# A change to a kernel

A Trainium2 kernel in raw Bass. Each change is traced through the code before it is run; then its result is given, and at the end why.

## The inputs

The reference program's inputs, by name, type and shape:

~~~text
L0_attn_x: float32 [4, 512, 128]
L0_attn_w_qkv: float32 [128, 384]
L0_attn_w_proj: float32 [128, 128]
L0_ffn_Wg: float32 [8, 128, 128]
L0_ffn_Wu: float32 [8, 128, 128]
L0_ffn_Wd: float32 [8, 128, 128]
L0_ffn_Wr: float32 [128, 8]
L0_ffn_temperature: float32 [1]
L1_attn_Wq: float32 [128, 128]
L1_attn_bq: float32 [128]
L1_attn_Wk: float32 [128, 128]
L1_attn_bk: float32 [128]
L1_attn_Wv: float32 [128, 128]
L1_attn_bv: float32 [128]
L1_attn_Wo: float32 [128, 128]
L1_attn_bo: float32 [128]
L1_ffn_router_w: float32 [32, 128]
L1_ffn_router_bias: float32 [32]
L1_ffn_gate_w: float32 [32, 128, 128]
L1_ffn_up_w: float32 [32, 128, 128]
L1_ffn_down_w: float32 [32, 128, 128]
L1_ffn_sgate_w: float32 [512, 128]
L1_ffn_sup_w: float32 [512, 128]
L1_ffn_sdown_w: float32 [128, 512]
~~~

## The kernel

This version passes the check below. Parts that the changes do not touch are left out, as marked.

~~~python
import math
from contextlib import ExitStack
import numpy as np
import concourse.bass as bass
from concourse import mybir
F32 = mybir.dt.float32
F32R = mybir.dt.float32r
U32 = mybir.dt.uint32
I32 = mybir.dt.int32
ALU = mybir.AluOpType
ACT = mybir.ActivationFunctionType
AX = mybir.AxisListType.X
P = 128
class Signal:
    def __init__(self, sem, step=1):
        self.sem, self.step, self.base = sem, step, 0
        self.inc = sem, step
    def __call__(self, n):
        return self.sem, self.base + n * self.step
    def ends(self, n):
        self.base += n * self.step
def build(nc, a, out):
    B, S, D = a["x"].shape
    T = B * S
    NT = T // P
    TB = S // P
    GW = 4 * P
    NG = T // GW
    PE, DVE, SCL, POOL, SP = nc.tensor, nc.vector, nc.scalar, nc.gpsimd, nc.sync
    with ExitStack() as ctx:
        def sb(name, shape, dt=F32, scope=ctx):
            return scope.enter_context(nc.sbuf_tensor(name, shape, dt))
        def signal(name, step=1):
            return Signal(ctx.enter_context(nc.semaphore(name)), step)
        banks = ctx.enter_context(nc.psum_tensor("banks", [P, 8, 512], F32))
        bank = [banks[:, n, :] for n in range(8)]
# ... lines 37 to 39 left out
        xn = rows_x[:, :, 0:D]
        xnT = sb("xnT", [P, T])
        ident = sb("ident", [P, P])
        ident2 = sb("ident2", [P, 64])
        headmask = sb("headmask", [P, 16])
# ... lines 45 to 47 left out
        ones, before = sb("ones", [P, P]), sb("before", [P, P])
# ... lines 49 to 75 left out
        wproj = load_small("wproj", [D, D], a["wproj"])
# ... lines 77 to 82 left out
        def constants():
# ... lines 84 to 114 left out
            for n in range(2):
                POOL.affine_select(out=upto[:, 32 * n:32 * n + 32], in_=ones[0:32, 0:32], compare_op=ALU.is_ge, fill=0.0,
                                   base=-n, pattern=[[1, 32]], channel_multiplier=-1).then_inc(*pool_const.inc)
# ... lines 118 to 132 left out
        def DV(instruction):
            instruction.then_inc(*dve_chain.inc)
            links["dve"] += 1
            DVE.wait_ge(*dve_chain(links["dve"]))
        def PO(instruction):
            instruction.then_inc(*pool_chain.inc)
            links["pool"] += 1
            POOL.wait_ge(*pool_chain(links["pool"]))
# ... lines 141 to 148 left out
        class Norm:
# ... lines 150 to 179 left out
            def copy(self, g):
                SCL.wait_ge(*self.transposed(g))
                SCL.copy(xnT[:, g * GW:(g + 1) * GW], bank[6][:, :]).then_inc(*xT_ready.inc)
# ... lines 183 to 187 left out
        x_high, x_low = sb("x_high", [P, T], F32R), sb("x_low", [P, T], F32R)
# ... lines 189 to 191 left out
                self.high, self.low = (sb(f"w_{n}{name}", [P, 2, P], F32R, scope) for n in ("high", "low"))
        kept = [Expert(f"{n}") for n in range(4)]
# ... lines 194 to 204 left out
        r_home = sb("r_home", [P, 4, NT, 32])
# ... lines 206 to 210 left out
        class FFN0:
            E = 8
# ... lines 213 to 278 left out
        NE, TOPK, SHARED = 32, 4, 4
        ROWS = P // 2
        PAIRS_OF_TILES = (T * TOPK // ROWS + NE) // 2
        QUADS = PAIRS_OF_TILES // 4
        SLOT, GOAL_WEIGHT, WEIGHT = slice(D, D + TOPK), slice(D + TOPK, ROW), slice(D + 2 * TOPK, ROW)
# ... lines 284 to 291 stand in the diff
            loaded = signal("routed_loaded", 16)
            w, scratch = sb("routed_w", [P, NE, 3 * P]), sb("routed_scratch", [P, 64 * P])
        routed = Routed()
        def parts_of(flat):
            taken = [0]
            def part(*shape):
                start = taken[0]
                taken[0] += math.prod(shape)
                piece = flat[:, start:taken[0]]
                return piece if len(shape) == 1 else piece.rearrange("p (a b) -> p a b", b=shape[1])
            return part
# ... lines 303 to 321 left out
        class Sorted:
# ... lines 323 to 344 left out
            def scalar_split(self, g):
                cols = slice(g * GW, (g + 1) * GW)
# ... lines 347 to 411 left out
            def vector_low(self, g):
                cols = slice(g * GW, (g + 1) * GW)
                DVE.wait_ge(*x_high_ready(self.splits + g + 1))
                DVE.tensor_tensor(x_low[:, cols], xnT[:, cols], x_high[:, cols], ALU.subtract).then_inc(*sorted_low_ready.inc)
            def tensor_logits(self, g):
# ... lines 417 to 421 left out
                for t in range(4):
                    cols = slice((4 * g + t) * P, (4 * g + t + 1) * P)
# ... lines 424 to 563 left out
                def sync_engine():
                    def load_rows(q):
                        for h in range(2):
                            SP.load(sp_register[8 * h:8 * h + 8], table[0:1, 1, h, 4 * q:4 * q + 8])
                    SP.wait_ge(*table_ready(1))
                    load_rows(0)
                    SP.wait_ge(*down_done(self.steps))
                    SP.wait_ge(*dispatched(4 * TOPK * NG))
                    for q in range(QUADS):
                        if q > 2:
                            SP.wait_ge(*quad(tT_mm, q - 3))
                            SP.wait_ge(*goal_ready(q - 2))
                        if q > 0 and q % 2 == 0:
                            load_rows(q)
                        for i in range(4):
                            for h in range(2):
                                row = SP.snap(sp_register[8 * h + 4 * (q % 2) + i], min_val=0, max_val=NE * T - ROWS)
                                SP.dma_start(tile[q % 3][ROWS * h:ROWS * h + ROWS, i, :], sorted_rows[bass.ds(row, ROWS), :]).then_inc(
                                    *(head_loaded if q == 0 and i > 1 else tile_loaded[q % 3]).inc)
                        if q == 3 and self.another:
                            load_experts(kept, a["ffn1_w"][0:4, :, :, :], 0)
                    for p in range(6):
                        SP.wait_ge(*returned[p](4 * len(range(p, QUADS, 6))))
                    for g in range(NG):
                        SP.dma_start(back[g].rearrange("p t n d -> p t (n d)"),
                                     expert_rows[g * TOPK * GW:(g + 1) * TOPK * GW, :].rearrange("(t p n) d -> p t (n d)", p=P, n=TOPK)
                                     ).then_inc(*back_loaded[g].inc)
# ... lines 591 to 884 left out
        def ffn0(updated, outer, norm, srt=None, following=None):
# ... lines 886 to 919 left out
            def sync_engine():
                if not first:
                    SP.wait_ge(*updated[-1])
                load_experts(fresh[0:4], a["ffn0_w"][known:known + 4, :, :, :], 0)
                if first:
                    load_x(2)
                    load_x(3)
                load_experts(fresh[4:8], a["ffn0_w"][4:8, :, :, :] if first else a["ffn1_w"][0:4, :, :, :], 1)
                if srt:
                    for c in range(8):
                        SP.dma_start(routed.w[:, 4 * c:4 * c + 4, :], a["ffn1_w"][4 + 4 * c:8 + 4 * c, :, :, :]
                                     .rearrange("e k c n -> k e (c n)")).then_inc(*routed.loaded.inc)
# ... lines 932 to 1015 left out
            def vector_engine():
                def split(g):
                    cols = slice(g * GW, (g + 1) * GW)
# ... lines 1019 to 1085 left out
            def tensor_engine():
                def gate_up(s):
# ... lines 1088 to 1090 left out
                    q, cols = s % 2, slice(g * GW, (g + 1) * GW)
# ... lines 1092 to 1157 left out
        H, HD, M = 16, 8, 64
        NK = H // 2
        R = S // M
        HALF = [slice(0, 64), slice(64, P)]
        res_done = signal("res_done")
        q_mm, k_mm, v_mm = signal("q_mm"), signal("k_mm"), signal("v_mm")
        q_ready, k_ready, v_ready = signal("q_ready"), signal("k_ready"), signal("v_ready")
        def attn0(updated, scope, norm):
            def own(name, shape):
# ... lines 1167 to 1180 stand in the diff
            K = [in_low(NK, M) for b in range(B)]
            KT = in_low(NK, M)
            E1 = [in_down(H * M) for p in range(2)]
            E1T = [own(f"E1T_{p}", [P, NK, P]) for p in range(2)]
# ... lines 1185 to 1221 stand in the diff
            bankY = bank[7], bank[6], bank[4], bank[5]
            bankW = bank[3], bank[5], bank[6], bank[7]
            def product(b):
                return banks[:, 2 * b:2 * b + 2, :].rearrange("p g (k c) -> p (g k) c", c=P)
# ... lines 1226 to 1232 left out
            def slot(i):
                return bank[4 + (i + i // 4) % 2]
            def slot_free(i):
                return yT_ready(i // 4) if i % 4 == 1 else e3t_ready(i - 2 + (i % 4 == 0))
# ... lines 1237 to 1253 stand in the diff
                    if b == 2:
                        norm.copy(NG - 1)
                    cols = slice(b * S, (b + 1) * S)
                    SCL.wait_ge(*q_mm(b + 1))
                    SCL.mul(qT[:, cols], bank[3 * (b % 2)][:, :], HD ** -0.5).then_inc(*q_ready.inc)
                    SCL.wait_ge(*v_mm(b + 1))
                    SCL.copy(v_sb[:, b * TB:(b + 1) * TB, :], bank[3 * (b % 2) + 2][:, :].rearrange("p (j d) -> p j d", d=D)).then_inc(*v_ready.inc)
# ... lines 1261 to 1267 left out
                def kernel2(n):
                    b, step = divmod(n, 4)
                    if step == 0 and b < B:
                        SCL.wait_ge(*k2_sub(b + 1))
                        SCL.activation(K[b][:, :, :], K[b][:, :, :], ACT.Exp).then_inc(*k2_exp.inc)
                    elif step == 2 and b < B:
# ... lines 1274 to 1276 left out
                        SCL.copy(KT[:, :, :], pv(bank[6])).then_inc(*KT_ready.inc)
                def evict3(i):
                    if not by_dve(i):
# ... lines 1280 to 1282 left out
                        SCL.copy(E3T[i % 8], slot(i)[:, :]).then_inc(*t3_act.inc)
                def evict_yT(q):
                    SCL.wait_ge(*yT_mm(q + 1))
                    SCL.copy(yT[:, q, :], bank[4 + q % 2][:, 0:P]).then_inc(*yT_ready.inc)
                for n in range(NI // 2 + 3):
# ... lines 1288 to 1293 left out
                    if 0 < n <= NI // 2:
                        evict3(2 * n - 2)
                        evict3(2 * n - 1)
                SCL.wait_ge(*y_ready(B))
# ... lines 1298 to 1332 stand in the diff
                def evict_k(b):
                    DVE.wait_ge(*k_mm(b + 1))
                    DVE.tensor_copy(kT[:, b * S:(b + 1) * S], bank[3 * (b % 2) + 1][:, :]).then_inc(*k_ready.inc)
                def sums(b, src, lm, ready):
                    DVE.wait_ge(*ready(b + 1))
                    return DVE.tensor_reduce(out=lm[:, b, :], in_=src[:, b * S:(b + 1) * S].rearrange("p (m r) -> p m r", r=R),
                                             axis=AX, op=ALU.add)
                def q_landmarks(b):
                    sums(b, qT, qlm, q_ready)
                def k_landmarks(b):
                    sums(b, kT, klm, k_ready).then_inc(*lm_sum.inc)
                    DVE.wait_ge(*lm_sum(b + 1))
                    for lm in (qlm, klm):
                        last = DVE.tensor_scalar(lm[:, b, :], lm[:, b, :], 1.0 / R, None, ALU.mult)
                    last.then_inc(*lm_ready.inc)
                def by_heads(b, half):
                    DVE.wait_ge(*lm_ready(b + 1))
# ... lines 1350 to 1352 left out
                    if half:
                        last.then_inc(*QB_ready.inc)
# ... lines 1355 to 1368 left out
                DVE.wait_ge(*attn0_const(1))
# ... lines 1370 to 1373 left out
                def kernel2(n):
# ... lines 1375 to 1386 left out
                    elif step == 1:
# ... lines 1388 to 1390 left out
                        DVE.tensor_tensor(kc[:, :, :], kc[:, :, :], m8(s2[:, :]), ALU.mult).then_inc(*k2_ready.inc)
                    elif step == 2:
                        DVE.wait_ge(*ksum_mm(b + 1))
                        DV(DVE.tensor_reduce(out=rden[:, b, :], in_=pv(bank2), axis=AX, op=ALU.max))
                        DVE.reciprocal(rden[:, b, :], rden[:, b, :]).then_inc(*rden_ready.inc)
                def evict3(i):
                    if by_dve(i):
# ... lines 1398 to 1400 left out
                        DVE.tensor_copy(E3T[i % 8], slot(i)[:, :]).then_inc(*t3_dve.inc)
# ... lines 1402 to 1417 left out
                DVE.wait_ge(*e3_ready(NI))
                DV(DVE.reciprocal(s3[:, :, :], s3[:, :, :]))
                for b in range(B):
                    DVE.wait_ge(*y_mm(b + 1))
                    for j in range(2):
                        yj = bankY[b][:, j * P:(j + 1) * P].rearrange("p (g j h d) -> p g j h d", j=2, h=2, d=HD)
                        for h, r in enumerate(HALF):
                            last = DVE.tensor_tensor(A[b][r, j:NK:2, M:TC], yj[r, :, j, h, :],
                                                     s3[r, b, j:NK:2].unsqueeze(2).broadcast_to([64, 4, HD]), ALU.mult)
                    last.then_inc(*y_ready.inc)
# ... lines 1428 to 1491 stand in the diff
                    cols = slice(b * S, (b + 1) * S)
                    bq, bk, bv = (bank[3 * (b % 2) + n] for n in range(3))
                    PE.wait_ge(*norm.ready(b))
                    if b == 1:
# ... lines 1496 to 1499 left out
                    if b > 1:
                        PE.wait_ge(*q_ready(b - 1))
                        PE.wait_ge(*k_ready(b - 1))
                        PE.wait_ge(*v_ready(b - 1))
                    PE.matmul(bq[:, :], wqkv[:, 0:D], xnT[:, cols], start=True, stop=True).then_inc(*q_mm.inc)
                    PE.matmul(bk[:, :], wqkv[:, D:2 * D], xnT[:, cols], start=True, stop=True).then_inc(*k_mm.inc)
# ... lines 1506 to 1510 left out
                PE.wait_ge(*q_ready(B))
                PE.wait_ge(*k_ready(B))
                PE.wait_ge(*v_ready(B))
                def scores3(i):
                    b, k, rows = item(i)
                    if i % NK == 0:
                        PE.wait_ge(*QB_ready(b + 1))
                    if i > 3:
                        PE.wait_ge(*e3_ready(i - 3))
                    PE.matmul(bank[i % 4][:, :], Qp(b, k)[rows], kT[rows, b * S:(b + 1) * S], start=True, stop=True).then_inc(*s3_mm.inc)
# ... lines 1521 to 1554 left out
                def values3(q):
                    PE.wait_ge(*e3t_ready(4 * q + 2))
                    PE.wait_ge(*e3t_ready(4 * q + 3))
                    for j in range(TB):
                        for i in range(4 * q, 4 * q + 4):
                            b, k, rows = item(i)
# ... lines 1561 to 1582 left out
                def times(b, X, cols, done):
                    for k in range(NK):
                        for r in HALF:
                            c = k % 4 * P
# ... lines 1587 to 1680 stand in the diff
            def own(name, shape):
                return sb(name, shape, F32, inner)
            NW = 2 * S // P - 1
            HALVES = [range(0, NW, 2), range(1, NW, 2)]
# ... lines 1685 to 1691 left out
            qT, kT = ([own(f"{n}{p}", [P, S]) for p in range(2)] for n in ("qT1", "kT1"))
# ... lines 1693 to 1695 left out
            done = [res_done(b + 1) for b in range(B)]
# ... lines 1697 to 1784 left out
            def vector_engine():
# ... lines 1786 to 1788 left out
                def maximum(b, h):
                    k = len(HALVES[h])
                    DVE.wait_ge(*sc_mm(2 * b + h + 1))
                    DVE.tensor_reduce(out=mw[:, b, WA * h:WA * h + k], in_=bank[h][:, 0:k * P].rearrange("p (w c) -> p w c", c=P),
                                      axis=AX, op=ALU.max, negate=True).then_inc(*mw_ready.inc)
# ... lines 1794 to 1799 left out
                def residual(b):
                    xs = x[:, b * TB:(b + 1) * TB, :]
                    DVE.wait_ge(*po_mm(b + 1))
                    DVE.tensor_tensor(xs, bank[6][:, :].rearrange("p (j d) -> p j d", d=D), xs, ALU.add).then_inc(*res_done.inc)
# ... lines 1804 to 1854 left out
            def tensor_engine():
# ... lines 1856 to 1897 left out
                def output(b):
                    PE.wait_ge(*(norm.ready(b + 1) if b + 1 < B else srt.norm.ready(b - 1)))
                    PE.matmul(bank[6][:, :], ones[:, :], bo_row[:, :].unsqueeze(1).broadcast_to([P, TB, D]), start=True, stop=False,
                              skip_group_check=True)
                    PE.wait_ge(*oT_ready(b + 1))
                    for j in range(TB):
                        last = PE.matmul(bank[6][:, j * P:(j + 1) * P], oT[b % 2][:, j * P:(j + 1) * P], wo1[:, :], start=False,
                                         stop=j == TB - 1, skip_group_check=True)
                    last.then_inc(*po_mm.inc)
# ... lines 1907 to 1961 left out
            for signal_of_b in (q_mm, k_mm, q_ready, k_ready, res_done):
                signal_of_b.ends(B)
            for signal_of_half in (v_mm, v_ready):
                signal_of_half.ends(2 * B)
# ... lines 1966 to 1972 stand in the diff
            one = Sorted("0", scope, norms[3], NG, 32, 3, 9, True)
            ffn0(updated, scope, norms[2], srt=one)
        with ExitStack() as scope:
            two = Sorted("1", scope, norms[5], 0, 0, 0, 0, False)
            attn1(one, scope, norms[4], two)
        stored = signal("stored", 16)
        o = out.rearrange("b (t p) d -> p (b t) d", p=P)
        for g in range(NG):
            two.vector_sum(g)
            SP.wait_ge(*two.combined[g])
            SP.dma_start(o[:, 4 * g:4 * g + 4, :], x[:, 4 * g:4 * g + 4, :]).then_inc(*stored.inc)
        SP.wait_ge(*stored(NG))
_X = "x wqkv wproj Wr temp WrT rbias Wq Wk Wv Wo bq bk bv bo ffn0_w ffn1_w".split()
def kernel(**inputs):
# ... lines 1987 to 1992 left out
    rows = lambda w: w.reshape(4, P, w.shape[1])
# ... lines 1994 to 2015 left out
~~~

## The check

Each version is built for the chip and then run in the instruction-level simulator with its race detector on. The run must end, and the outputs must be finite and agree with the reference within bounds. A version can fail by a data race, a semaphore race, a deadlock, NaN or inf, wrong values, a read of memory that it has not written, or a refusal by the build. The simulator fills memory that was never written with NaN and refuses most reads of bytes that still belong to an earlier tile.

## Change 1, to the kernel above

~~~diff
--- before.py
+++ after.py
@@ -284,8 +284,8 @@
         sorted_rows = nc.dram_tensor("sorted_rows", (NE * T, ROW), F32, kind="Internal").ap()
         expert_rows = nc.dram_tensor("expert_rows", (TOPK * T + 4 * QUADS * P, D), F32, kind="Internal").ap()
         zeroed = signal("zeroed", 16)
-        def clear_sorted_rows():
-            for c in range(NE * T // (16 * P)):
+        def clear_sorted_rows(chunks):
+            for c in chunks:
                 SP.dma_start(sorted_rows[c * 16 * P:(c + 1) * 16 * P, :].rearrange("(p r) w -> p r w", r=16),
                              zeros[:, :].unsqueeze(1).broadcast_to([P, 16, ROW])).then_inc(*zeroed.inc)
         class Routed:
@@ -1167,14 +1167,21 @@
                 return sb(name, shape, F32, scope)
             in_high, in_low, in_down = (parts_of(flat) for flat in (
                 routed.scratch[:, :], routed.w[:, 0:20, :].rearrange("p e c -> p (e c)"), routed.w[:, 20:NE, :].rearrange("p e c -> p (e c)")))
-            qT, kT = own("qT", [P, T]), in_high(T)
+            qT, kT = r_home[:, :, :, :].rearrange("p a t e -> p (a t e)"), in_high(T)
             v_sb = in_high(NT, D)
             klm, qlm = in_low(B, M), in_low(B, M)
-            QB, KB = in_high(B, H * M), own("KB", [P, B, H * M])
-            m1 = [own(f"m1_{p}", [P, NK]) for p in range(2)]
-            r1 = own("r1", [P, NK, 2])
+            QB = in_high(B, H * M)
+            GH, STACK = 32, 96
+            NG4, MAXROWS = P // GH, slice(STACK, STACK + H)
+            qS = sb("qS", [STACK + H, NG4, T], F32R, scope)
+            KS = [home[0:STACK + H, n * H * M:(n + 1) * H * M] for home in (x_high, x_low) for n in range(2)]
+            KL = [kept[b].w[0:STACK, 0:2, :].rearrange("p c n -> p (c n)") for b in range(B)]
+            k_high, k_low = xn[:, 0:2, :], xn[:, 2:4, :]
+            hm4 = own("hm4", [STACK, 4])
+            mrow = own("mrow", [P, 4, P])
             E3 = sg + hT
-            yT = own("yT", [P, 2 * B, P])
+            yT = xnT[:, 0:2 * B * P].rearrange("p (n c) -> p n c", c=P)
+            svT = [xnT[:, (2 + p) * GW:(3 + p) * GW] for p in range(2)]
             PAIRS = (0, 2, 4, 6, 1, 3, 5, 7)
             m3, s3 = own("m3", [P, B, NK]), own("s3", [P, B, NK])
             m2, s2, rden = own("m2", [P, NK]), own("s2", [P, NK]), own("rden", [P, B, NK])
@@ -1185,37 +1192,59 @@
             TC = M + HD
             A, Q = ([in_low(NK, TC) for b in range(B)] for n in ("A", "Q"))
             y = [A[b][:, :, M:TC] for b in range(B)]
-            A_part = [in_down(NK, M) for b in range(B)]
+            staged = [in_down(GW) for n in range(4)]
+            A_part = [t.rearrange("p (k m) -> p k m", m=M) for t in staged]
+            staged = [t.bitcast(F32R) for t in staged]
             y_part = [own(f"y_part{b}", [P, NK, HD]) for b in range(B)]
             E3T = [half for e in [t[:, :, :].rearrange("p k c -> p (k c)") for t in E1T] + [t[:, :] for t in E1]
                    for half in (e[:, 0:GW], e[:, GW:2 * GW])]
             scaled = E1T + [e[:, :].rearrange("p (k c) -> p k c", c=P) for e in E1]
-            WC = 2 * HD + 2
-            WB = own("WB", [P, B, NK, WC])
-            sv = [own(f"sv{p}", [P, D]) for p in range(2)]
-            svT = [own(f"svT{p}", [P, D]) for p in range(2)]
+            E1T2 = [E3T, [flat[:, n * GW:(n + 1) * GW] for flat in (kT, v_sb[:, :, :].rearrange("p t d -> p (t d)")) for n in range(4)]]
+            late = parts_of(QB[:, :, :].rearrange("p b c -> p (b c)"))
+            WV, OS, REP, R1 = (late(n) for n in (B * NK * GH, NK * GH, 4 * P, P))
+            WV = WV.rearrange("p (b k c) -> p b k c", b=B, c=GH)
+            OS, REP = OS.rearrange("p (k c) -> p k c", c=GH), REP.rearrange("p (s f) -> p s f", f=P)
             def m8(ap2):
                 return ap2.unsqueeze(2).broadcast_to([P, NK, M])
             def pv(b):
                 return b[:, :].rearrange("p (k m) -> p k m", m=M)
             attn0_const = signal("attn0_const")
             def attn0_constants():
-                PO(POOL.memset(WB[:, :, :, :], 0.0))
-                PO(POOL.memset(WB[0:64, :, :, 2 * HD:2 * HD + 1], 1.0))
-                POOL.memset(WB[64:P, :, :, 2 * HD + 1:WC], 1.0).then_inc(*attn0_const.inc)
-                POOL.wait_ge(*attn0_const(1))
-            lm_sum, lm_ready, QB_ready, KB_ready = (signal(n) for n in ("lm_sum", "lm_ready", "QB_ready", "KB_ready"))
+                for n in range(3):
+                    PO(POOL.tensor_copy(hm4[GH * n:GH * n + GH, :], headmask[GH * n:GH * n + GH, 4 * n:4 * n + 4]))
+                POOL.memset(mrow[:, :, :], 0.0).then_inc(*attn0_const.inc)
+            def late_constants():
+                POOL.wait_ge(*k2_mm(B))
+                POOL.wait_ge(*s3_mm(NI))
+                PO(POOL.memset(WV[:, :, :, :], 0.0))
+                PO(POOL.memset(OS[:, :, :], 0.0))
+                PO(POOL.memset(REP[:, :, :], 1.0))
+                for k in range(NK):
+                    for h, r in enumerate(HALF):
+                        for c in (2 * k + h, 2 * k + h + H):
+                            last = POOL.memset(OS[r, k, c:c + 1], 1.0)
+                PO(last)
+                PO(POOL.affine_select(out=REP[:, :, :], in_=REP[:, :, :], compare_op=ALU.is_ge, fill=0.0,
+                                      base=0, pattern=[[8 * GH, 4], [1, P]], channel_multiplier=-8))
+                POOL.affine_select(out=REP[:, :, :], in_=REP[:, :, :], compare_op=ALU.is_ge, fill=0.0,
+                                   base=7, pattern=[[-8 * GH, 4], [-1, P]], channel_multiplier=8).then_inc(*late_const.inc)
+            lm_sum, lm_ready, QB_ready, late_const = (signal(n) for n in ("lm_sum", "lm_ready", "QB_ready", "late_const"))
+            q_split, k_split, KS_ready = signal("q_split"), signal("k_split"), signal("KS_ready")
+            q_stacked, k_stacked = [signal(f"q_stacked{b}", 16) for b in range(B)], signal("k_stacked", 16)
             s3_mm, m3_ready, e3_ready, t3_mm = signal("s3_mm"), signal("m3_ready"), signal("e3_ready"), signal("t3_mm")
             t3_act, t3_dve, yT_mm, yT_ready, y_mm = (signal(n) for n in ("t3_act", "t3_dve", "yT_mm", "yT_ready", "y_mm"))
             k2_mm, k2_sub, k2_exp, k2_ready = signal("k2_mm"), signal("k2_sub"), signal("k2_exp"), signal("k2_ready")
             ksum_mm, kt_mm, rden_ready, KT_ready = signal("ksum_mm"), signal("kt_mm"), signal("rden_ready"), signal("KT_ready")
             kk_mm, A_ready, y_ready = signal("kk_mm"), signal("A_ready"), signal("y_ready")
-            AA_mm, QQ_mm = ([signal(f"{n}{b}") for b in range(B)] for n in ("AA_mm", "QQ_mm"))
-            Q_ready, next_ready = ([signal(f"{n}{b}") for b in range(B)] for n in ("Q_ready", "next_ready"))
-            scaled_ready, part_ready = ([signal(f"{n}{b}") for b in range(B)] for n in ("scaled_ready", "part_ready"))
+            AA_mm, QQ_mm, Q_ready, next_ready, scaled_ready, part_ready = (
+                signal(n) for n in ("AA_mm", "QQ_mm", "Q_ready", "next_ready", "scaled_ready", "part_ready"))
+            def turn(signal_of_turn, n, b):
+                return signal_of_turn(B * (n - 1) + b + 1)
             W_mm, W_ready = signal("W_mm"), signal("W_ready")
-            s1_mm, e1_in, e1_ready, t1_mm, t1_ready = (signal(n) for n in ("s1_mm", "e1_in", "e1_ready", "t1_mm", "t1_ready"))
-            sv_mm, sv_ready, svT_mm, svT_ready, pr_mm = (signal(n) for n in ("sv_mm", "sv_ready", "svT_mm", "svT_ready", "pr_mm"))
+            s1_mm, m1_ready, mT_mm, mT_ready = (signal(n) for n in ("s1_mm", "m1_ready", "mT_mm", "mT_ready"))
+            sT_mm, e1_ready, sv_mm, total_ready = (signal(n) for n in ("sT_mm", "e1_ready", "sv_mm", "total_ready"))
+            rep_mm, svT_ready, pr_mm = (signal(n) for n in ("rep_mm", "svT_ready", "pr_mm"))
+            values_out = signal("values_out")
             NI = B * NK
             Qp = lambda b, k: QB[:, b, k * 2 * M:(k + 1) * 2 * M]
             bank2 = bank[7]
@@ -1237,17 +1266,46 @@
             def pool_engine():
                 norm.power(NG - 1)
                 attn0_constants()
-                hm = headmask[:, :].unsqueeze(2).broadcast_to([P, H, M])
                 for b in range(B):
-                    POOL.wait_ge(*lm_ready(b + 1))
-                    POOL.tensor_tensor(KB[:, b, :].rearrange("p (h m) -> p h m", m=M),
-                                       klm[:, b, :].unsqueeze(1).broadcast_to([P, H, M]), hm, ALU.mult).then_inc(*KB_ready.inc)
-                    POOL.wait_ge(*KB_ready(b + 1))
+                    high, low = staged[2 * (b % 2):2 * (b % 2) + 2]
+                    POOL.wait_ge(*q_ready(b + 1))
+                    if b > 1:
+                        POOL.wait_ge(*q_stacked[b - 2](12))
+                    PO(POOL.tensor_copy(high, qT[:, b * S:(b + 1) * S]))
+                    POOL.tensor_tensor(low, qT[:, b * S:(b + 1) * S], high, ALU.subtract).then_inc(*q_split.inc)
+                POOL.wait_ge(*lm_ready(B))
+                k4 = klm[:, :, :].rearrange("p (a b) m -> p a (b m)", a=2)
+                PO(POOL.tensor_copy(k_high.bitcast(F32R), k4))
+                POOL.tensor_tensor(k_low.bitcast(F32R), k4, k_high, ALU.subtract).then_inc(*k_split.inc)
+                POOL.wait_ge(*k_split(1))
+                for b in range(B):
+                    PO(POOL.tensor_copy(KS[b][MAXROWS, :].rearrange("p (h m) -> p h m", m=M),
+                                        ident[MAXROWS, MAXROWS].unsqueeze(2).broadcast_to([H, H, M])))
+                POOL.wait_ge(*k_stacked(12 * B))
+                for b in range(B):
+                    POOL.tensor_tensor(KS[b][0:STACK, :].rearrange("p (g j m) -> p g j m", g=NG4, m=M),
+                                       KL[b].rearrange("p (g m) -> p g m", m=M).unsqueeze(2).broadcast_to([STACK, NG4, 4, M]),
+                                       hm4[:, :].unsqueeze(1).unsqueeze(3).broadcast_to([STACK, NG4, 4, M]), ALU.mult).then_inc(*KS_ready.inc)
+                late_constants()
                 for n in range(5):
                     for b in range(B):
-                        POOL.wait_ge(*scaled_ready[b](n + 1))
+                        POOL.wait_ge(*turn(scaled_ready, n + 1, b))
                         POOL.tensor_tensor(A_part[b][:, :, :], scaled[b][:, :, 0:M], scaled[b][:, :, M:2 * M],
-                                           ALU.add).then_inc(*part_ready[b].inc)
+                                           ALU.add).then_inc(*part_ready.inc)
+            def sync_engine():
+                for b in range(B):
+                    high, low = staged[2 * (b % 2):2 * (b % 2) + 2]
+                    SP.wait_ge(*q_split(b + 1))
+                    for n, part in enumerate((high, high, low)):
+                        for g in range(NG4):
+                            SP.dma_start(qS[GH * n:GH * n + GH, g, b * S:(b + 1) * S].bitcast(F32), part[GH * g:GH * g + GH, :].bitcast(F32)).then_inc(*q_stacked[b].inc)
+                SP.wait_ge(*k_split(1))
+                for n, part in enumerate((k_high, k_low, k_high)):
+                    for g in range(NG4):
+                        for b in range(B):
+                            SP.dma_start(KL[b][GH * n:GH * n + GH, M * g:M * g + M],
+                                         part[GH * g:GH * g + GH, b // 2, M * (b % 2):M * (b % 2) + M]).then_inc(*k_stacked.inc)
+                clear_sorted_rows(range(NE // 2, NE))
             def scalar_engine():
                 SCL.wait_ge(*smalls)
                 for b in range(B):
@@ -1298,35 +1356,38 @@
                 for n in range(5):
                     for b in range(B):
                         if n:
-                            SCL.wait_ge(*next_ready[b](n))
+                            SCL.wait_ge(*turn(next_ready, n, b))
                         SCL.mul(scaled[b][:, :, 0:M], A[b][:, :, 0:M], 0.84375)
                     for b in range(B):
-                        SCL.wait_ge(*Q_ready[b](n + 1))
-                        SCL.mul(scaled[b][:, :, M:2 * M], Q[b][:, :, 0:M], -0.6875).then_inc(*scaled_ready[b].inc)
-                def exp1(t):
-                    for h in range(2):
-                        SCL.wait_ge(*e1_in(2 * t + h + 1))
-                        e = E1[t % 2][:, h * 512:(h + 1) * 512]
-                        SCL.activation(e, e, ACT.Exp).then_inc(*e1_ready.inc)
-                def evict1(t):
-                    for h in range(2):
-                        SCL.wait_ge(*t1_mm(2 * t + h + 1))
-                        if t > 1:
-                            SCL.wait_ge(*sv_mm(t - 1))
-                        SCL.copy(E1T[t % 2][:, 4 * h:4 * h + 4, :],
-                                 bank[3 + h][:, :].rearrange("p (k t) -> p k t", t=P)).then_inc(*t1_ready.inc)
-                def evict_sv(t):
-                    SCL.wait_ge(*svT_mm(t + 1))
-                    if t > 1:
-                        SCL.wait_ge(*pr_mm(t - 1))
-                    SCL.copy(svT[t % 2][:, :], bank[6][:, 0:P]).then_inc(*svT_ready.inc)
-                for n in range(NT + 3):
-                    if n < NT:
-                        exp1(n)
-                    if 0 < n <= NT:
-                        evict1(n - 1)
-                    if n > 2:
-                        evict_sv(n - 3)
+                        SCL.wait_ge(*turn(Q_ready, n + 1, b))
+                        SCL.mul(scaled[b][:, :, M:2 * M], Q[b][:, :, 0:M], -0.6875).then_inc(*scaled_ready.inc)
+                def rows_of_maxima(b, half):
+                    SCL.wait_ge(*mT_mm(2 * b + half + 1))
+                    if b:
+                        SCL.wait_ge(*sT_mm(NK * b))
+                    cols = slice(half * 2 * P, (half + 1) * 2 * P)
+                    SCL.copy(qS[MAXROWS, :, b * S + cols.start:b * S + cols.stop],
+                             bank[7][MAXROWS, cols].unsqueeze(1).broadcast_to([H, NG4, 2 * P])).then_inc(*mT_ready.inc)
+                def exp1(b, i):
+                    SCL.wait_ge(*sT_mm(NK * b + i + 1))
+                    if b > 1:
+                        SCL.wait_ge(*sv_mm(2 * (b - 2) + i // 4 + 1))
+                    SCL.activation(E1T2[b % 2][PAIRS[i]], bank[3 + i % 2][:, :], ACT.Exp).then_inc(*e1_ready.inc)
+                def evict_values(b):
+                    SCL.wait_ge(*sv_mm(2 * b + 2))
+                    if b > 1:
+                        SCL.wait_ge(*pr_mm(b - 1))
+                    SCL.copy(svT[b % 2], bank[5][:, :]).then_inc(*values_out.inc)
+                rows_of_maxima(0, 0)
+                rows_of_maxima(0, 1)
+                for b in range(B):
+                    for i in range(NK):
+                        exp1(b, i)
+                        if b and i == 1:
+                            evict_values(b - 1)
+                        if b + 1 < B and i in (5, 7):
+                            rows_of_maxima(b + 1, (i - 5) // 2)
+                evict_values(B - 1)
             def vector_engine():
                 DVE.wait_ge(*smalls)
                 hm = headmask[:, :].unsqueeze(2).broadcast_to([P, H, M])
@@ -1428,64 +1489,72 @@
                 DVE.wait_ge(*y_ready(B))
                 def combine(out, in0, scalar, in1, op1):
                     return DVE.scalar_tensor_tensor(out=out, in0=in0, scalar=scalar, in1=in1, op0=ALU.mult, op1=op1)
-                def softmax1(t, h):
-                    i = 2 * t + h
+                def maxima(i):
+                    b, t, h = i // 8, i // 2 % 4, i % 2
                     DVE.wait_ge(*s1_mm(i + 1))
-                    if t > 1:
-                        DVE.wait_ge(*t1_mm(2 * t - 2))
-                    DV(DVE.tensor_reduce(out=m1[h][:, :], in_=pv(bank[i % 3]), axis=AX, op=ALU.max))
-                    DVE.tensor_tensor(E1[t % 2][:, h * 512:(h + 1) * 512].rearrange("p (k m) -> p k m", m=M),
-                                      pv(bank[i % 3]), m8(m1[h][:, :]), ALU.subtract).then_inc(*e1_in.inc)
+                    if b:
+                        DVE.wait_ge(*mT_mm(2 * (b - 1) + t // 2 + 1))
+                    DVE.tensor_reduce(out=mrow[:, t, STACK + 8 * h:STACK + 8 * h + 8], in_=pv(bank[i % 2]), axis=AX, op=ALU.max,
+                                      negate=True).then_inc(*m1_ready.inc)
                 for n in range(6):
                     for b in range(B):
-                        DVE.wait_ge(*AA_mm[b](n + 1))
+                        DVE.wait_ge(*turn(AA_mm, n + 1, b))
                         combine(Q[b][:, :, 0:M], A[b][:, :, 0:M], -3.5, product(b)[:, :, 0:M], ALU.add)
                         combine(Q[b][:, :, M:TC], y[b], 3.5, product(b)[:, :, M:TC], ALU.subtract)
                         combine(y_part[b][:, :, :], y[b], 13 / 2.75, product(b)[:, :, M:TC],
-                                ALU.subtract).then_inc(*Q_ready[b].inc)
+                                ALU.subtract).then_inc(*Q_ready.inc)
                     for b in range(B):
-                        DVE.wait_ge(*QQ_mm[b](n + 1))
+                        DVE.wait_ge(*turn(QQ_mm, n + 1, b))
                         if n < 5:
-                            DVE.wait_ge(*part_ready[b](n + 1))
+                            DVE.wait_ge(*turn(part_ready, n + 1, b))
                             combine(A[b][:, :, 0:M], product(b)[:, :, 0:M], -0.25, A_part[b][:, :, :], ALU.add)
-                        DVE.wait_ge(*Q_ready[b](n + 1))
+                        DVE.wait_ge(*turn(Q_ready, n + 1, b))
                         combine(y[b], y_part[b][:, :, :], 2.75, product(b)[:, :, M:TC],
-                                ALU.add).then_inc(*next_ready[b].inc)
-                        DVE.wait_ge(*next_ready[b](n + 1))
+                                ALU.add).then_inc(*next_ready.inc)
+                        DVE.wait_ge(*turn(next_ready, n + 1, b))
                         if n == 5 and b in (1, 2):
-                            softmax1(0, b - 1)
+                            maxima(b - 1)
                 def evict_w(b):
                     DVE.wait_ge(*W_mm(b + 1))
+                    w = bankW[b][:, :].rearrange("p (j i m) -> p j i m", i=2, m=M)
                     for h, r in enumerate(HALF):
-                        last = DVE.scalar_tensor_tensor(
-                            out=WB[r, b, :, HD * h:HD * h + HD], in0=bankW[b][r, :].rearrange("p (k m) -> p k m", m=M)[:, :, M - HD:M],
-                            scalar=0.25 ** 6, in1=rden[r, b, :].unsqueeze(2).broadcast_to([64, NK, HD]), op0=ALU.mult, op1=ALU.mult)
+                        for i in range(2):
+                            c = 16 * i + HD * h
+                            last = DVE.scalar_tensor_tensor(
+                                out=WV[r, b, i:NK:2, c:c + HD], in0=w[r, :, i, M - HD:M],
+                                scalar=0.25 ** 6, in1=rden[r, b, i:NK:2].unsqueeze(2).broadcast_to([64, 4, HD]), op0=ALU.mult, op1=ALU.mult)
                     last.then_inc(*W_ready.inc)
+                def reciprocals(b):
+                    DVE.wait_ge(*sv_mm(2 * b + 2))
+                    DVE.reciprocal(R1[:, :], bank[2][:, 0:P]).then_inc(*total_ready.inc)
+                def divide1(b):
+                    DVE.wait_ge(*rep_mm(b + 1))
+                    DVE.wait_ge(*values_out(b + 1))
+                    DVE.tensor_tensor(svT[b % 2], svT[b % 2], bank[6][:, :], ALU.mult).then_inc(*svT_ready.inc)
+                def residual(b):
+                    xb = x[:, b * TB:(b + 1) * TB, :]
+                    DVE.wait_ge(*pr_mm(b + 1))
+                    DVE.tensor_tensor(xb, bank[2][:, :].rearrange("p (j d) -> p j d", d=D), xb, ALU.add).then_inc(*res_done.inc)
+                DVE.wait_ge(*late_const(1))
                 evict_w(0)
-                softmax1(1, 0)
-                def divide1(t):
-                    o = bank[5][:, 0:NK * WC].rearrange("p (k c) -> p k c", c=WC)
-                    DVE.wait_ge(*sv_mm(t + 1))
-                    if t > 1:
-                        DVE.wait_ge(*svT_mm(t - 1))
-                    DV(DVE.reciprocal(r1[:, :, :], o[:, :, 2 * HD:WC]))
-                    DVE.tensor_tensor(sv[t % 2][:, :].rearrange("p (k h d) -> p k h d", h=2, d=HD),
-                                      o[:, :, 0:2 * HD].rearrange("p k (h d) -> p k h d", d=HD),
-                                      r1[:, :, :].unsqueeze(3).broadcast_to([P, NK, 2, HD]), ALU.mult).then_inc(*sv_ready.inc)
-                def residual(t):
-                    DVE.wait_ge(*pr_mm(t + 1))
-                    DVE.tensor_tensor(x[:, t, :], bank[7][:, 0:D], x[:, t, :], ALU.add).then_inc(*res_done.inc)
-                for n in range(1, NT + 4):
-                    if n < NT:
-                        if n > 1:
-                            softmax1(n, 0)
-                        softmax1(n, 1)
-                    if n < B:
-                        evict_w(n)
-                    if 1 < n <= NT + 1:
-                        divide1(n - 2)
-                    if n > 3:
-                        residual(n - 4)
+                maxima(2)
+                evict_w(1)
+                maxima(3)
+                evict_w(2)
+                maxima(4)
+                evict_w(3)
+                for i in range(5, 8):
+                    maxima(i)
+                for b in range(B + 1):
+                    for i in range(8):
+                        if b + 1 < B:
+                            maxima(8 * (b + 1) + i)
+                        if b and i == 1:
+                            reciprocals(b - 1)
+                        if b and i == 3:
+                            divide1(b - 1)
+                        if b and i == 5:
+                            residual(b - 1)
             def tensor_engine():
                 PE.wait_ge(*smalls)
                 for b in range(B):
@@ -1587,94 +1656,138 @@
                             last = PE.matmul(bank[2 * b + k // 4][r, c + cols.start:c + cols.stop], X[r, k, 0:M], X[r, k, cols],
                                              start=True, stop=True)
                     last.then_inc(*done.inc)
-                def scores1(t, h):
-                    i = 2 * t + h
-                    if i < 3:
-                        PE.wait_ge(*next_ready[i // 2](6))
-                        PE.wait_ge(*KB_ready(1))
+                def scores1(i):
+                    b, t, h = i // 8, i // 2 % 4, i % 2
+                    if i < 2:
+                        PE.wait_ge(*turn(next_ready, 6, 0))
                     else:
-                        PE.wait_ge(*e1_in(i - 2))
-                    if t % TB == 0 and h == 0:
-                        PE.wait_ge(*KB_ready(t // TB + 1))
-                    PE.matmul(bank[i % 3][:, :], qT[:, t * P:(t + 1) * P], KB[:, t // TB, h * 512:(h + 1) * 512],
-                              start=True, stop=True).then_inc(*s1_mm.inc)
+                        PE.wait_ge(*m1_ready(i - 1))
+                    if i % 8 == 0:
+                        PE.wait_ge(*KS_ready(b + 1))
+                        PE.wait_ge(*q_stacked[b](12))
+                    rows = slice(b * S + t * P, b * S + (t + 1) * P)
+                    for g in (2 * h, 2 * h + 1):
+                        last = PE.matmul(bank[i % 2][:, (g % 2) * 4 * M:(g % 2 + 1) * 4 * M], qS[0:STACK, g, rows],
+                                         KS[b][0:STACK, 4 * M * g:4 * M * (g + 1)], start=True, stop=True)
+                    last.then_inc(*s1_mm.inc)
                 for n in range(6):
                     for b in range(B):
                         if n == 0:
                             PE.wait_ge(*y_ready(b + 1 if b < 2 else B))
                         else:
-                            PE.wait_ge(*next_ready[b](n))
-                        times(b, A[b], slice(0, TC), AA_mm[b])
+                            PE.wait_ge(*turn(next_ready, n, b))
+                        times(b, A[b], slice(0, TC), AA_mm)
                     for b in range(B):
                         if n == 5 and b > 1:
-                            scores1(0, b - 2)
-                        PE.wait_ge(*Q_ready[b](n + 1))
-                        times(b, Q[b], slice(0, TC), QQ_mm[b])
+                            scores1(b - 2)
+                        PE.wait_ge(*turn(Q_ready, n + 1, b))
+                        times(b, Q[b], slice(0, TC), QQ_mm)
                 def landmark_values(b):
-                    PE.wait_ge(*next_ready[min(b + 1, B - 1)](6))
+                    PE.wait_ge(*turn(next_ready, 6, min(b + 1, B - 1)))
                     for k in range(NK):
                         for r in HALF:
                             last = PE.matmul(bankW[b][r, k * M:(k + 1) * M], K[b][r, k, :], A[b][r, k, HD:TC], start=True, stop=True)
                     last.then_inc(*W_mm.inc)
+                def turn_maxima(b, half):
+                    PE.wait_ge(*m1_ready(8 * b + 4 * half + 4))
+                    if b == half == 0:
+                        PE.wait_ge(*W_ready(B))
+                    else:
+                        PE.wait_ge(*mT_ready(2 * b + half))
+                    for t in (2 * half, 2 * half + 1):
+                        last = PE.transpose(bank[7][:, t * P:(t + 1) * P], mrow[:, t, :], ident[:, :])
+                    last.then_inc(*mT_mm.inc)
+                def scores_turned(b, i):
+                    g = NK * b + i
+                    k = PAIRS[i]
+                    if i == 0:
+                        PE.wait_ge(*mT_ready(2 * b + 2))
+                    if g > 1:
+                        PE.wait_ge(*e1_ready(g - 1))
+                    PE.matmul(bank[3 + i % 2][:, :], KS[b][:, 2 * M * k:2 * M * (k + 1)], qS[:, k // 2, b * S:(b + 1) * S],
+                              start=True, stop=True).then_inc(*sT_mm.inc)
+                def values1(b, c):
+                    PE.wait_ge(*e1_ready(NK * b + 4 * c + 4))
+                    if b and c == 0:
+                        PE.wait_ge(*values_out(b))
+                        PE.wait_ge(*res_done(b))
+                    e1 = E1T2[b % 2]
+                    for j in range(4):
+                        PE.matmul(bank[5][GH * j:GH * j + GH, :], WV[:, b, 2 * j + c, :], e1[2 * j + c], start=c == 0, stop=c == 1)
+                    for j in range(4):
+                        for n in range(4):
+                            last = PE.matmul(bank[2][GH * n:GH * n + GH, 0:P], OS[:, 2 * j + c, :], e1[2 * j + c][:, n * P:(n + 1) * P],
+                                             start=c == j == 0, stop=c == 1 and j == 3)
+                    last.then_inc(*sv_mm.inc)
+                def spread1(b):
+                    PE.wait_ge(*total_ready(b + 1))
+                    for n in range(4):
+                        rows = slice(GH * n, GH * n + GH)
+                        last = PE.matmul(bank[6][:, n * P:(n + 1) * P], REP[rows, n, :], R1[rows, :], start=True, stop=True)
+                    last.then_inc(*rep_mm.inc)
+                def output(b):
+                    PE.wait_ge(*svT_ready(b + 1))
+                    for j in range(TB):
+                        last = PE.matmul(bank[2][:, j * P:(j + 1) * P], svT[b % 2][:, j * P:(j + 1) * P], wproj[:, :], start=True, stop=True)
+                    last.then_inc(*pr_mm.inc)
                 landmark_values(0)
-                scores1(1, 0)
-                def transpose1(t):
-                    PE.wait_ge(*e1_ready(2 * t + 2))
-                    if t == 0:
-                        PE.wait_ge(*W_ready(1))
-                    for h in range(2):
-                        if t:
-                            PE.wait_ge(*t1_ready(2 * t - 1 + h))
-                        for k in range(4):
-                            last = PE.transpose(bank[3 + h][:, k * P:(k + 1) * P], E1[t % 2][:, (4 * h + k) * P:(4 * h + k + 1) * P], ident[:, :])
-                        last.then_inc(*t1_mm.inc)
-                def values1(t):
-                    b = t // TB
-                    PE.wait_ge(*t1_ready(2 * t + 2))
-                    if t:
-                        PE.wait_ge(*sv_ready(t))
-                    else:
-                        PE.wait_ge(*W_ready(2))
-                    for k in range(NK):
-                        last = PE.matmul(bank[5][:, k * WC:(k + 1) * WC], E1T[t % 2][:, k, :], WB[:, b, k, :], start=True, stop=True)
-                    last.then_inc(*sv_mm.inc)
-                def transpose_sv(t):
-                    PE.wait_ge(*sv_ready(t + 1))
-                    if t:
-                        PE.wait_ge(*svT_ready(t))
-                    else:
-                        PE.wait_ge(*W_ready(3))
-                    PE.transpose(bank[6][:, 0:P], sv[t % 2][:, :], ident[:, :]).then_inc(*svT_mm.inc)
-                def output(t):
-                    PE.wait_ge(*svT_ready(t + 1))
-                    if t:
-                        PE.wait_ge(*res_done(t))
-                    else:
-                        PE.wait_ge(*W_ready(B))
-                    PE.matmul(bank[7][:, 0:D], svT[t % 2][:, :], wproj[:, :], start=True, stop=True).then_inc(*pr_mm.inc)
-                for n in range(1, NT + 4):
-                    if n < NT:
-                        if n > 1:
-                            scores1(n, 0)
-                        scores1(n, 1)
-                    if n < B:
-                        landmark_values(n)
-                    if 0 < n <= NT:
-                        transpose1(n - 1)
-                    if 1 < n <= NT + 1:
-                        values1(n - 2)
-                    if 2 < n <= NT + 2:
-                        transpose_sv(n - 3)
-                    if n > 3:
-                        output(n - 4)
+                scores1(2)
+                landmark_values(1)
+                scores1(3)
+                landmark_values(2)
+                scores1(4)
+                landmark_values(3)
+                for i in range(5, 8):
+                    scores1(i)
+                turn_maxima(0, 0)
+                turn_maxima(0, 1)
+                for b in range(B + 1):
+                    ahead = 8 * (b + 1) if b + 1 < B else None
+                    if b < B:
+                        scores_turned(b, 0)
+                        scores_turned(b, 1)
+                    if ahead:
+                        scores1(ahead)
+                        scores1(ahead + 1)
+                    if b:
+                        values1(b - 1, 1)
+                    if b < B:
+                        scores_turned(b, 2)
+                        scores_turned(b, 3)
+                    if ahead:
+                        scores1(ahead + 2)
+                        scores1(ahead + 3)
+                    if b:
+                        spread1(b - 1)
+                    if b < B:
+                        scores_turned(b, 4)
+                    if ahead:
+                        scores1(ahead + 4)
+                        scores1(ahead + 5)
+                        turn_maxima(b + 1, 0)
+                    if b < B:
+                        scores_turned(b, 5)
+                    if b:
+                        output(b - 1)
+                    if b < B:
+                        scores_turned(b, 6)
+                    if ahead:
+                        scores1(ahead + 6)
+                        scores1(ahead + 7)
+                    if b < B:
+                        scores_turned(b, 7)
+                        values1(b, 0)
+                    if ahead:
+                        turn_maxima(b + 1, 1)
+            sync_engine()
             pool_engine()
             scalar_engine()
             vector_engine()
             tensor_engine()
-            done = [res_done(TB * (b + 1)) for b in range(B)]
+            done = [res_done(b + 1) for b in range(B)]
             for signal_of_b in (q_mm, k_mm, v_mm, q_ready, k_ready, v_ready):
                 signal_of_b.ends(B)
-            res_done.ends(NT)
+            res_done.ends(B)
             return done
         def attn1(earlier, outer, norm, srt):
             inner = outer.enter_context(ExitStack())
@@ -1966,7 +2079,7 @@
         constants()
         with ExitStack() as scope:
             updated = ffn0([s(1) for s in x_loaded], scope, norms[0], following=norms[1])
-        clear_sorted_rows()
+        clear_sorted_rows(range(NE // 2))
         with ExitStack() as scope:
             updated = attn0(updated, scope, norms[1])
         with ExitStack() as scope:
~~~

### Trace

1. Hunks in order.
- `clear_sorted_rows(chunks)`: the zeroing of `sorted_rows` can now be split.
- attn0 buffers: `qT` in `r_home`; new `qS`, `KS` (in `x_high`/`x_low`), `KL` (in `kept[b].w`), `k_high`/`k_low` (in `xn`), `hm4`, `mrow`; `yT`/`svT` in `xnT`; `staged` shares bytes with `A_part`; `WV, OS, REP, R1` in `QB`; per-batch signals merged through `turn`.
- Pool: q split, k split, KS build, `late_constants`, part sums. New SP stream with 48 q and 48 k DMAs, then the second half of the clear.
- ScalarE, VectorE, PE: softmax 1 in turned form, banks 0-7. `res_done` now ends at B. The top-level clear covers only `range(NE // 2)`.

2. Sizes, with B=4, S=512, T=2048. `in_high`: 2048+2048+4096=8192, exactly `64*P`. `in_low`: 512+2048+512+8*576=7680=20*384. `in_down`: printed 2048+2048=4096 of 4608. `late`: 1024+256+512+128=1920 of 4096. Own tensors add 32768+2048+16=34832 B and drop 16384+8192+4096+2304+1024+1024+64+64=33152 B. Growth is 1680 B; the total cannot be formed from the printed lines.

3. Merged signals. `turn(next_ready, 6, 0)` = 4*5+0+1 = 21. VectorE increments in n-major, b-minor order, so 21 is batch 0 of round 5. AA, QQ, Q, scaled and part follow the same order, each from one engine. The waits match.

4. Stacked layout. `qS[32n+r, g]` holds q feature 32g+r in (high, high, low); `KL` holds k in (high, low, high). `hm4` takes `headmask[32n+r, 4n+j]`, which is r//8==j. Products give hh+hl+lh. `KS` column (g,j,m) is head 4g+j. Pair k reads group k//2, which matches. `MAXROWS` holds the identity against `-max` rows. A rounded maximum cancels because numerator and sum use the same exponentials.

5. Values layout. `c = 16*i + HD*h` and output rows `GH*j` give 32j+16i+8h+d, the natural head order. For `REP`, p=32n+c and s=n: f-8c>=0 and 7-f+8c>=0, so eight columns per head for c<16. `OS` fills all 32 rows, so no reciprocal meets zero.

6. Accumulation groups. Bank 5 has one start per quadrant at c=0. Bank 2 has `start=c == j == 0` per quadrant n, and `output(b-1)` is issued before `values1(b,0)`. `PE.wait_ge(*res_done(b))` and `values_out(b)` protect the reuse. No start cuts an open group.

7. Does the turned loop deadlock? In trip b, ScalarE after `exp1(b,5)` waits for `sT_mm(8(b+1))`. PE's `scores_turned(b,7)` needs `e1_ready(8b+6)`, which is exactly exp 5. Before it, `scores1(a+7)` needs maxima a+5, issued before `residual(b-1)`. `output(b-1)` needs `divide1(b-1)`, which needs `rep_mm(b)` and `values_out(b)`, both earlier. `turn_maxima(b+1,1)` needs `mT_ready(2b+3)` and maxima a+7, both reachable. The last trip, b=4, has only `values1(3,1)`, `spread1(3)`, `output(3)`. It closes.

8. Bank handover. `landmark_values(0)` uses bank 3 after `turn(next_ready,6,1)`; bank 5 is taken after batch 2, bank 6 after batch 3. `turn_maxima(0,0)` waits `W_ready(B)` before banks 3, 5, 6 and 7 are reused. `scores1(i)` waits `m1_ready(i-1)`, so two banks suffice.

9. Aliases. `E1T2[1]` lies in `kT`/`v_sb`, last read by earlier PE work, and for b>1 the `sv_mm` wait frees each half. `late_constants` waits `k2_mm(B)` and `s3_mm(NI)` before touching `QB`. First users of `r_home` and `kept[b].w` lie in omitted lines, so nothing is guessed about them.

10. Who protects `staged`? For b=2 Pool waits `q_stacked[0](12)`, for b=3 `q_stacked[1](12)`. SP then reads `staged[0..3]` again in the DMAs of b=2 and b=3. Pool next writes those bytes as `A_part[b]` in the `part_ready` loop. Its waits before that are `lm_ready(B)`, `k_split(1)`, `k_stacked(12 * B)`, `k2_mm(B)`, `s3_mm(NI)`, its own `PO` chain, and `scaled_ready`. None is `q_stacked[2]` or `q_stacked[3]`.

11. Could another engine carry it? PE waits `q_stacked[b](12)` only in `scores1(8b)`. The first is issued at n=5, after part round 0; those for b=2 and 3 come later still. `scaled_ready` 1 depends on A, Q and AA products only. So no semaphore path orders those DMA reads before the Pool write.

12. Does `k_stacked(48)` cover them by queue? The Trainium skill's DMA page says completion is not FIFO per issuing engine. It also says that within one queue of one SDMA engine a later completed descriptor implies earlier reads have finished. All these DMAs have 32 partitions, so the physical write-after-read may be covered on silicon. A detector working from semaphores would see two unordered accesses.

13. `spread1` issues four matmuls with `REP[rows, n, :]` at row groups 0/32/64/96, all into bank 6 across all partitions. The skill's PSUM page says different row tiles must not write one bank and quadrant at the same time. No wait separates the four. That is a second bank-conflict candidate in the same class.

14. The clear: 16+16 chunks equals the former 32, so `zeroed` totals hold. `q_stacked` has 12 increments per batch and `k_stacked` 48, as waited.

15. Weighing. Arithmetic, counts and the deadlock check close. The first doubtful place met is the Pool write of `A_part` over `staged` without `q_stacked[2]`/`[3]`; `spread1` comes second. The forecast is a data race, with real uncertainty, because queue order may cover the first and the simulator may not model the second.

Verdict before the run: it fails with a data race (chance of passing: 50 in 100).

### Result

The version failed with a data race.

~~~text
PsumBankConflict: PSUM bank conflict (core 0): PE WRITE(banks) and the earlier PE WRITE(banks) both use PSUM bank 6, partitions 0-31, and nothing orders them: the earlier instruction is PE instruction #1806 and engine PE is only synchronized with PE instructions through #1799. PSUM collision: two Tensor Engine matmuls from different row tiles (stationary operands at SBUF partitions 0 and 32, tiling mode 32x128) write the same PSUM bank quadrant (partitions 0-127 and 0-127) without ordering. The PE array runs different row tiles of one tiling mode concurrently; on trn2 this is NRT error 1004 (PSUM_COLLISION) at 4 or more fp32 columns per matmul and silently wrong sums at 1-2 columns.
Prior Instruction I-4502 :  PE Matmult wait:S[total_ready]>=1 out=[dt.float32@banks_set+3072:[[4096, 128], [1, 128]]] in=[dt.float32@routed_scratch_set+5888:[[8192, 32], [1, 128]], dt.float32@routed_scratch_set+5376:[[8192, 32], [1, 128]]] start_tensor_calc=True stop_tensor_calc=True tile_size=(32, 128) tile_position=(0, 0) 
Current Instruction I-4503 :  PE Matmult out=[dt.float32@banks_set+3200:[[4096, 128], [1, 128]]] in=[dt.float32@routed_scratch_set+268032:[[8192, 32], [1, 128]], dt.float32@routed_scratch_set+267648:[[8192, 32], [1, 128]]] start_tensor_calc=True stop_tensor_calc=True tile_size=(32, 128) tile_position=(32, 0) 
~~~

## Trying a fix

Step 13 found this fault: I-4502 and I-4503 are `spread1`'s `n` = 0 and 1, row tiles 0 and 32, both writing bank 6. A repair must order the matmuls or give all four one row tile; `REP`'s zeros permit full-height operands without waits.

~~~diff
--- before.py
+++ after.py
@@ -1723,6 +1723,5 @@
                     PE.wait_ge(*total_ready(b + 1))
                     for n in range(4):
-                        rows = slice(GH * n, GH * n + GH)
-                        last = PE.matmul(bank[6][:, n * P:(n + 1) * P], REP[rows, n, :], R1[rows, :], start=True, stop=True)
+                        last = PE.matmul(bank[6][:, n * P:(n + 1) * P], REP[:, n, :], R1[:, :], start=True, stop=True)
                     last.then_inc(*rep_mm.inc)
                 def output(b):
~~~

`REP[p, n, f]` is one only at p = 32n + f//8, so the rows added to each product meet zeros. `OS` fills all 32 rows of each quadrant, so `R1` is finite everywhere and the sums stay the same. All four matmuls then share one row tile, in queue order. No count or buffer changes. The run reached batch 0 of `spread1` with no report on `staged`, which queue order may cover; later batches and the numerical bounds remain untested. Chance of passing: 73 in 100.

The patched version passed the check.

The patched version passed, so its sums stayed within bounds in every batch; it was not run on a chip. The patch cures the fault with no added wait and gives up only the overlap of four row tiles. The text before the patch says "A repair must order the matmuls or give all four one row tile"; separate banks for the row tiles would also do. The printed lines show no other place to mend.

## Why change 1 failed

The Trainium skill's page "PSUM — Partial Sum Buffer" decides it: two TensorE writes from different row tiles of one tiling mode collide by bank and quadrant, even at disjoint columns, with nothing but queue order between them. Before the change VectorE applied the reciprocals itself in `divide1`, so no such matmuls existed; the half-height ones in `times` write different quadrants.

On a chip. A chip would be harmed. The PSUM page and the message both give error 1004 at 4 or more fp32 columns from different row tiles, and each matmul here writes 128.

The trace in hindsight. The trace's forecast was right, but its leading cause was wrong; the reported fault was ranked second.

Step 13 decided it, but its words "a second bank-conflict candidate in the same class" are false: the first candidate, on `staged`, concerns DMA reads and a Pool write in SBUF, not a PSUM bank.

Step 12, "A detector working from semaphores would see two unordered accesses", is false: the patched version keeps those `staged` lines and waits and raised nothing. Within one ring a later packet's write comes after an earlier packet's read. The q and k DMAs have 32 partitions each, so both spread over the same 16 rings of SP's queue, and `k_stacked(12 * B)` covers the earlier reads. The conclusion of step 11, "no semaphore path orders those DMA reads before the Pool write", is false for the same reason: Pool's wait on `k_stacked(12 * B)`, together with ring order, gives that path.

The recounts of 1680 B, 8192, 7680, 1920 and value 21 hold. The passing run settles the build's space and the simulated deadlock doubt. Step 9 left `r_home` and `kept[b].w` to omitted lines.

To carry over. When a change slices matmul operands to row groups of 32 or 64 partitions, check that no two unordered matmuls from different row tiles of one tiling mode write the same PSUM bank and quadrant, even at disjoint columns. If the stationary operand is already zero outside its group and the moving rows are finite, compare with the full-height form.
